# A change to a kernel

A Trainium2 kernel in Tile for eight cores. Each change is traced through the code before it is run; then its result is given, and at the end why.

## The inputs

From the reference program:

~~~python
kernel_name = 'mk_conv_seq_d1_conv_nchw512_372756'
_drawn_inputs = setup_float32
def setup_float32(seed: int = 0):
    np.random.seed(seed)
    _w = jnp.asarray
    def _rec_inputs():
        import jax
        import jax.numpy as jnp
        _gk = jax.random.key(0)
        x = 7.22e-05 + 1 * jax.random.normal(jax.random.fold_in(_gk, 1), (16, 512, 32, 32), jnp.float32)
        return x
    x = _rec_inputs()
    def _L0_conv_setup():
        import jax, jax.numpy as jnp
        import numpy as np
        NUM_GROUPS = 32
        EPS = 1e-06
        NUM_HEADS = 8
        def group_norm32(x, gamma, beta):
            b, c, h, w = x.shape
            xf = x.astype(jnp.float32).reshape(b, NUM_GROUPS, -1)
            mean = xf.mean(axis=-1, keepdims=True)
            var = xf.var(axis=-1, keepdims=True)
            xn = ((xf - mean) * jax.lax.rsqrt(var + EPS)).reshape(b, c, h, w)
            xn = xn * gamma[None, :, None, None] + beta[None, :, None, None]
            return xn.astype(x.dtype)
        key = jax.random.key(0)
        ks = jax.random.split(key, 4)
        b, c, h, w = (16, 512, 32, 32)
        x = jax.random.normal(ks[0], (b, c, h, w), dtype=jnp.float32)
        w_qkv = jax.random.normal(ks[1], (3 * c, c), dtype=jnp.float32) * (1.0 / np.sqrt(c))
        b_qkv = jnp.zeros((3 * c,), dtype=jnp.float32)
        w_proj = jax.random.normal(ks[2], (c, c), dtype=jnp.float32) * (1.0 / np.sqrt(c))
        b_proj = jnp.zeros((c,), dtype=jnp.float32)
        gamma = jnp.ones((c,), dtype=jnp.float32)
        beta = jnp.zeros((c,), dtype=jnp.float32)
        return {'x': x, 'w_qkv': w_qkv, 'b_qkv': b_qkv, 'w_proj': w_proj, 'b_proj': b_proj, 'gamma': gamma, 'beta': beta}
    _L0_conv_all = _L0_conv_setup()
    _L0_conv_in = {k: v for k, v in _L0_conv_all.items() if k in ('w_qkv', 'b_qkv', 'w_proj', 'b_proj', 'gamma', 'beta', )}
    del _L0_conv_all
    return {
        "x": x,
        "L0_conv_w_qkv": _L0_conv_in["w_qkv"],
        "L0_conv_b_qkv": _L0_conv_in["b_qkv"],
        "L0_conv_w_proj": _L0_conv_in["w_proj"],
        "L0_conv_b_proj": _L0_conv_in["b_proj"],
        "L0_conv_gamma": _L0_conv_in["gamma"],
        "L0_conv_beta": _L0_conv_in["beta"],
    }
def setup_float32(seed=0):
    import zlib
    import numpy as np
    out = dict(_drawn_inputs(seed))
    spreads = {'L0_conv_b_qkv': (0.0, 0.1),
     'L0_conv_b_proj': (0.0, 0.1),
     'L0_conv_gamma': (1.0, 0.2),
     'L0_conv_beta': (0.0, 0.1)}
    factors = {}
    for name, (base, spread) in spreads.items():
        noise = np.random.default_rng([zlib.crc32(name.encode()), seed]).standard_normal(out[name].shape)
        drawn = base * np.exp(spread * noise) if base else spread * noise
        out[name] = jnp.asarray(drawn.astype(out[name].dtype))
    for name, factor in factors.items():
        out[name] = (out[name] * factor).astype(out[name].dtype)
    return out
def setup_inputs():
    return {k: jnp.asarray(v).astype(jnp.bfloat16) for k, v in setup_float32(0).items()}
~~~

## The kernel

This version passes the check below.

~~~python
import concourse.bass as bass
import concourse.tile as tile
from concourse import mybir
from concourse.masks import make_identity
from concourse.libnrt import PhysicalAddress
from concourse.kernels.custom_comms.operand import get_peer_info
BF = mybir.dt.bfloat16
F32 = mybir.dt.float32
ACT = mybir.ActivationFunctionType
OP = mybir.AluOpType
ET = mybir.EngineType
L2P = {PhysicalAddress.from_phys(p).to_logical(): PhysicalAddress.from_phys(p) for p in range(128)}
NB = 2
NT = 4
HW = 1024
SCALE = 0.125
CYC = 3
RZ_LO = 1e-30
RZ_HI = 1e30
EPS = 1e-6
KORD = (0, 2, 3, 1)
LAG1 = (14, 14, 14, 14, 14, 14, 13, 13, 12, 11, 10, 9, 8, 6, 4, 2)
SLICES = {0: [(0, 512), (512, 512)], 1: [(0, 512), (512, 256), (768, 256)]}
def input_shard_spec():
    return {"x": (("core_a", "core_b", "hbm"), None, None, None)}
class Step:
    __slots__ = ("b", "si", "n0", "ns", "pair", "ms", "unit")
class Unit:
    __slots__ = ("b", "si", "n0", "ns", "pair", "steps", "idx", "ptiles")
def build_units():
    units = []
    for b in range(NB):
        combos = []
        for si, (n0, ns) in enumerate(SLICES[b]):
            for pair in range(4):
                combos.append((si, n0, ns, pair))
        for si, n0, ns, pair in combos:
            u = Unit()
            u.b, u.si, u.n0, u.ns, u.pair, u.idx = b, si, n0, ns, pair, len(units)
            u.steps = []
            u.ptiles = {}
            units.append(u)
    steps = []
    for u in units:
        per = 512 // u.ns
        for m0 in range(0, 8, per):
            s = Step()
            s.b, s.si, s.n0, s.ns, s.pair, s.unit = u.b, u.si, u.n0, u.ns, u.pair, u
            s.ms = list(range(m0, m0 + per))
            u.steps.append(len(steps))
            steps.append(s)
    return units, steps
def kernel(tc, ins, outs):
    nc = tc.nc
    out = outs[0]
    x, wqkv, bqkv = ins["x"], ins["L0_conv_w_qkv"], ins["L0_conv_b_qkv"]
    wproj, bproj = ins["L0_conv_w_proj"], ins["L0_conv_b_proj"]
    gamma, beta = ins["L0_conv_gamma"], ins["L0_conv_beta"]
    units, steps = build_units()
    pieces = [(b, si, n0, ns) for b in range(NB) for si, (n0, ns) in enumerate(SLICES[b])]
    LAST = pieces[-1][:2]
    parts = [(p[0], p[1], p[3], c0, c1) for p in pieces for c0, c1 in ([(0, 2), (2, 4)] if p[0] == 1 else [(0, 4)])]
    SBLAND = [(1, 1), (1, 2)]
    NEAR = [(1, 2, 3), (4, 5, 6, 7)]
    ALL = [(1, 2, 3, 4, 5, 6, 7)]
    sem_no = {}
    land = {}
    for b, si, ns, c0, c1 in parts:
        for g, ranks in enumerate(NEAR if b == 1 else ALL):
            sem_no[b, si, c0, g] = len(sem_no)
            if (b, si) not in SBLAND:
                land[b, si, c0, g] = nc.dram_tensor(f"land_{b}_{si}_{c0}_{g}", [len(ranks), (c1 - c0) * 128, ns], BF)
    redo = [nc.dram_tensor(f"redo_{b}", [8, 512, HW], BF) for b in range(NB)]
    from contextlib import ExitStack
    with ExitStack() as st:
        def pool(name, bufs=1, **kw):
            return st.enter_context(tc.tile_pool(name=name, bufs=bufs, **kw))
        const = pool("const")
        psS = pool("psS", 3, space=bass.MemoryType.PSUM)
        psM = pool("psM", 2, space=bass.MemoryType.PSUM)
        ppool = pool("ppool", 26)
        work = pool("work", 2)
        opool = pool("opool", 2)
        oopool = pool("oopool", 3)
        otpool = pool("otpool", 3)
        xs = [const.tile([128, NT, HW], BF, name=f"x{b}") for b in range(NB)]
        xn = [const.tile([128, NT, HW], BF, name=f"xn{b}") for b in range(NB)]
        wT = const.tile([128, NT, 1536], BF, name="wT")
        wpT = const.tile([128, NT, 512], BF, name="wpT")
        qk = [[const.tile([128, 2, HW], BF, name=f"qk{b}_{p}") for p in range(4)] for b in range(NB)]
        vv = [[const.tile([128, 8, 65], BF, name=f"v{b}_{m}") for m in range(8)] for b in range(NB)]
        ident = const.tile([128, 128], BF, name="ident")
        gmat = const.tile([128, 128], F32, name="gmat")
        par = const.tile([24, 128], BF, name="par")
        parT = const.tile([128, 24], F32, name="parT")
        gm1 = const.tile([128, 128], F32, name="gm1")
        bvb = const.tile([128, 512], BF, name="bvb")
        rzall = const.tile([128, 128], F32, name="rzall")
        def xsrc(b, t):
            return x[b, t * 128:(t + 1) * 128].rearrange("p h w -> p (h w)")
        for t, h in ((0, 1), (0, 0), (2, 0), (2, 1), (1, 0), (3, 0), (1, 1), (3, 1)):
            nc.sync.dma_start(out=xs[0][:, t, h * 512:(h + 1) * 512], in_=xsrc(0, t)[:, h * 512:(h + 1) * 512])
        nc.gpsimd.dma_start(out=par[0:4], in_=gamma.rearrange("(t p) -> t p", p=128))
        nc.gpsimd.dma_start(out=par[4:8], in_=beta.rearrange("(t p) -> t p", p=128))
        nc.gpsimd.dma_start(out=par[8:12], in_=bproj.rearrange("(t p) -> t p", p=128))
        nc.gpsimd.dma_start(out=par[12:24], in_=bqkv.rearrange("(t p) -> t p", p=128))
        for k in KORD:
            nc.sync.dma_start(out=wT[:, k, 0:1024], in_=wqkv[0:1024, k * 128:(k + 1) * 128], transpose=True)
        for k in range(NT):
            nc.sync.dma_start(out=wT[:, k, 1024:1536], in_=wqkv[1024:1536, k * 128:(k + 1) * 128], transpose=True)
        for k in range(NT):
            nc.sync.dma_start(out=wpT[:, k, :], in_=wproj[:, k * 128:(k + 1) * 128], transpose=True)
        nc.sync.dma_start(out=bvb[:], in_=bqkv[1024:1536].rearrange("(a n) -> a n", a=1).to_broadcast([128, 512]))
        nc.sync.dma_start(out=xs[1][:], in_=x[1].rearrange("(t p) h w -> p t (h w)", p=128))
        st.enter_context(tc.manual_schedule(engines={ET.PE, ET.DVE, ET.Activation, ET.Pool}))
        make_identity(nc, ident[:])
        nc.gpsimd.memset(gmat[:], 1.0 / 16)
        nc.gpsimd.affine_select(out=gmat[:].rearrange("p (g j) -> p g j", j=16), in_=gmat[:].rearrange("p (g j) -> p g j", j=16),
                                pattern=[[-16, 8], [0, 16]], compare_op=OP.is_ge, fill=0.0, base=0, channel_multiplier=1)
        nc.gpsimd.affine_select(out=gmat[:].rearrange("p (g j) -> p g j", j=16), in_=gmat[:].rearrange("p (g j) -> p g j", j=16),
                                pattern=[[16, 8], [0, 16]], compare_op=OP.is_ge, fill=0.0, base=15, channel_multiplier=-1)
        nc.gpsimd.tensor_scalar(gm1[:], gmat[:], 0.25, None, op0=OP.mult)
        for b in range(NB):
            for m in range(8):
                nc.gpsimd.memset(vv[b][m][:, :, 64:65], 1.0)
        def mm_tile(shape, dtype, name):
            return psM.tile(shape, dtype, name=name, tag="mm")
        wm = const.tile([128, 512], BF, name="wm")
        nc.vector.memset(wm[:], 0.0)
        epst = const.tile([128, 1], F32, name="epst")
        nc.vector.memset(epst[:], EPS)
        mhalf = const.tile([128, NT], F32, name="mhalf")
        nc.vector.memset(mhalf[:], -0.5)
        sq = const.tile([128, 1], F32, name="sq")
        nc.scalar.activation(sq[:], epst[:], ACT.Sqrt)
        def warm(n):
            wps = psS.tile([128, 2, 512], F32, name="wps", tag="s")
            for i in range(n):
                nc.tensor.matmul(wps[:, 0], wm[:, 0:128], wm[:], start=True, stop=True)
        gT, bT, bpT, bqT = parT[:, 0:4], parT[:, 4:8], parT[:, 8:12], parT[:, 12:24]
        shift = [const.tile([128, NT], F32, name=f"shift{b}") for b in range(NB)]
        st2s = const.tile([128, NT, 2], F32, name="st2s")
        gain = [const.tile([128, NT], F32, name=f"gain{b}") for b in range(NB)]
        raw = const.tile([128, NT, 5, 3], F32, name="raw")
        def stats0():
            nc.vector.memset(raw[:], 0.0)
            junk = xn[1][:, 0, 0:512]
            for t, h in ((0, 1), (2, 0), (3, 0)):
                src = xs[0][:, t, h * 512:(h + 1) * 512]
                nc.scalar.activation(junk, src, ACT.Identity, scale=1.0 / 256, accum_out=raw[:, t, 4, 1:2])
                nc.scalar.activation(junk, src, ACT.Square, accum_out=raw[:, t, 4, 2:3])
            for c, t, h in ((0, 0, 0), (0, 2, 1), (0, 1, 0), (2, 1, 1), (0, 3, 1)):
                nc.vector.bn_stats(raw[:, t, c:c + 2].rearrange("p a f -> p (a f)"), xs[0][:, t, h * 512:(h + 1) * 512])
            nc.vector.scalar_tensor_tensor(raw[:, :, 0:4, 0], raw[:, :, 0:4, 1], 256.0, raw[:, :, 0:4, 1], op0=OP.mult, op1=OP.mult)
            warm(16)
            gp = mm_tile([128, NT, 5, 3], F32, "gp")
            nc.tensor.matmul(gp[:].rearrange("p t c k -> p (t c k)"), gm1[:], raw[:].rearrange("p t c k -> p (t c k)"), start=True, stop=True)
            ptp = mm_tile([128, 24], BF, "ptp")
            nc.tensor.transpose(ptp[:], par[:], ident[0:24, 0:24])
            var = work.tile([128, NT], F32, name="var")
            gs = work.tile([128, NT, 2], F32, name="gs")
            nc.vector.tensor_reduce(gs[:, :, 0], gp[:, :, :, 1], axis=mybir.AxisListType.X, op=OP.add)
            nc.vector.tensor_reduce(gs[:, :, 1], gp[:, :, :, 0::2], axis=mybir.AxisListType.XY, op=OP.add)
            nc.vector.tensor_tensor(var[:], gs[:, :, 0], gs[:, :, 0], op=OP.mult)
            nc.vector.scalar_tensor_tensor(var[:], gs[:, :, 1], 1.0 / 256, var[:], op0=OP.mult, op1=OP.subtract)
            nc.vector.tensor_scalar(var[:], var[:], 0.0, None, op0=OP.max)
            rstd = work.tile([128, NT], F32, name="rstd")
            nc.scalar.activation(rstd[:], var[:], ACT.Sqrt, bias=epst[:])
            nc.vector.tensor_copy(parT[:], ptp[:])
            warm(5)
            nc.vector.reciprocal(rstd[:], rstd[:])
            nc.vector.tensor_tensor(gain[0][:], gT, rstd[:], op=OP.mult)
            nc.vector.tensor_tensor(shift[0][:], gs[:, :, 0], gain[0][:], op=OP.mult)
            nc.vector.tensor_tensor(shift[0][:], bT, shift[0][:], op=OP.subtract)
        def stat_tiles(b, t):
            bs = work.tile([128, 2, 6], F32, name=f"bs{t}")
            for h in range(2):
                nc.vector.bn_stats(bs[:, h], xs[b][:, t, h * 512:(h + 1) * 512])
            st2 = st2s[:, t]
            nc.vector.bn_aggr(st2, bs[:].rearrange("p a f -> p (a f)"))
            nc.vector.scalar_tensor_tensor(st2[:, 1:2], st2[:, 0:1], st2[:, 0:1], st2[:, 1:2], op0=OP.mult, op1=OP.add)
        def stat_fin(b):
            gp = mm_tile([128, NT, 2], F32, "gp")
            nc.tensor.matmul(gp[:].rearrange("p t k -> p (t k)"), gmat[:], st2s[:].rearrange("p t k -> p (t k)"), start=True, stop=True)
            var = work.tile([128, NT], F32, name="var")
            mean = work.tile([128, NT], F32, name="mean")
            nc.vector.tensor_copy(mean[:], gp[:, :, 0])
            nc.vector.tensor_tensor(var[:], mean[:], mean[:], op=OP.mult)
            nc.vector.tensor_tensor(var[:], gp[:, :, 1], var[:], op=OP.subtract)
            rstd = work.tile([128, NT], F32, name="rstd")
            nc.vector.tensor_scalar(var[:], var[:], 0.0, EPS, op0=OP.max, op1=OP.add)
            nc.gpsimd.tensor_tensor(rstd[:], var[:], mhalf[:], op=OP.pow)
            nc.gpsimd.tensor_tensor(gain[b][:], rstd[:], gT, op=OP.mult)
            nc.gpsimd.tensor_tensor(shift[b][:], mean[:], gain[b][:], op=OP.mult)
            nc.gpsimd.tensor_tensor(shift[b][:], bT, shift[b][:], op=OP.subtract)
        def xnorm(b, t, h=None):
            hs = slice(0, HW) if h is None else slice(h * 512, h * 512 + 512)
            g, f = gain[b][:, t:t + 1], shift[b][:, t:t + 1]
            if b == 0 and t == 1:
                nc.scalar.activation(xn[b][:, t, hs], xs[b][:, t, hs], ACT.Identity, bias=f, scale=g)
            else:
                (nc.gpsimd if b else nc.vector).tensor_scalar(xn[b][:, t, hs], xs[b][:, t, hs], g, f, op0=OP.mult, op1=OP.add)
        stats0()
        for h in range(2):
            for t in KORD:
                xnorm(0, t, h)
        def f_qk(b, pair, which, half):
            def go():
                ps = mm_tile([128, 512], F32, "qkps")
                ot = which * 4 + pair
                for k in KORD:
                    nc.tensor.matmul(ps[:], wT[:, k, ot * 128:(ot + 1) * 128], xn[b][:, k, half * 512:(half + 1) * 512],
                                     start=(k == KORD[0]), stop=(k == KORD[-1]))
                nc.vector.tensor_scalar(qk[b][pair][:, which, half * 512:(half + 1) * 512], ps[:], bqT[:, ot:ot + 1], None, op0=OP.add)
            return go
        def f_v(b, m):
            def go():
                ps = mm_tile([128, 512], F32, "vps")
                for k in range(NT):
                    nc.tensor.matmul(ps[:], xn[b][:, k, m * 128:(m + 1) * 128], wT[:, k, 1024:1536],
                                     start=(k == 0), stop=(k == NT - 1))
                nc.vector.tensor_tensor(vv[b][m][:, :, 0:64], ps[:].rearrange("p (h d) -> p h d", d=64),
                                        bvb[:].rearrange("p (h d) -> p h d", d=64), op=OP.add)
            return go
        o_tiles = {}
        oT_tiles = {}
        avs = {}
        zoff = [0]
        def f_av(u, es):
            nt = u.ns // 128
            ne = len(es)
            groups = [(q, e, j) for q, e in enumerate(es) for j in range(nt)]
            def mm(av, q, e, j, m, start, stop):
                c = (q * nt + j) * 65
                pt, off = u.ptiles[m]
                nc.tensor.matmul(av[:, c:c + 65], pt[:, e, off + j * 128: off + (j + 1) * 128],
                                 vv[u.b][m][:, u.pair * 2 + e, :], start=start, stop=stop)
            def evac(av):
                z0 = zoff[0]
                zoff[0] += ne * nt
                if es[0] == 0:
                    o_tiles[u.idx] = oopool.tile([128, nt, 128], BF, name="o", tag="o")
                rz = rzall[:, z0:z0 + ne * nt].rearrange("p (e n a) -> p e n a", e=ne, a=1)
                avv = av[:, 0:ne * nt * 65].rearrange("p (e n d) -> p e n d", e=ne, d=65)
                nc.vector.reciprocal(rz, avv[:, :, :, 64:65])
                ov = o_tiles[u.idx][:, :, es[0] * 64:(es[-1] + 1) * 64].rearrange("p n (e d) -> p e n d", e=ne)
                nc.vector.tensor_tensor(ov, avv[:, :, :, 0:64], rz.to_broadcast([128, ne, nt, 64]), op=OP.mult)
            def go():
                av = mm_tile([128, 512], F32, "av")
                for g in groups:
                    for m in range(8):
                        mm(av, *g, m, m == 0, m == 7)
                evac(av)
            def tail(between):
                av = mm_tile([128, 512], F32, "av")
                for m0, m1, fn in ((0, 4, between[0]), (4, 6, between[1]), (6, 8, None)):
                    for m in range(m0, m1):
                        for g in groups:
                            mm(av, *g, m, m == 0 and g == groups[0], m == 7 and g == groups[-1])
                    if fn:
                        fn()
                evac(av)
            go.tail = tail
            return go
        def f_tr(u):
            nt = u.ns // 128
            def go():
                key = (u.b, u.si)
                if key not in oT_tiles:
                    oT_tiles[key] = otpool.tile([128, 4, u.ns], BF, name=f"oT{u.ns}", tag="oT")
                tp = mm_tile([128, u.ns], BF, "trps")
                for j in range(nt):
                    nc.tensor.transpose(tp[:, j * 128:(j + 1) * 128], o_tiles[u.idx][:, j], ident[:])
                nc.vector.tensor_copy(oT_tiles[key][:, u.pair], tp[:])
            return go
        y_tiles = {}
        def f_proj(b, si, n0, ns, ct):
            def go():
                key = (b, si)
                if ct == 0:
                    y_tiles[key] = opool.tile([128, NT, ns], BF, name=f"y{ns}", tag="y")
                ps = mm_tile([128, ns], F32, "pjps")
                for k in range(NT):
                    nc.tensor.matmul(ps[:], wpT[:, k, ct * 128:(ct + 1) * 128], oT_tiles[key][:, k], start=(k == 0), stop=(k == NT - 1))
                nc.vector.scalar_tensor_tensor(y_tiles[key][:, ct], ps[:], bpT[:, ct:ct + 1], xs[b][:, ct, n0:n0 + ns], op0=OP.add, op1=OP.add)
                if ct == NT - 1:
                    send(b, si, n0, ns, (2 * b, NT))
                elif b == 1 and ct == 1:
                    send(b, si, n0, ns, (0, 2))
            return go
        for b, si, ns, c0, c1 in parts:
            for g in range(2):
                if (b, si) in SBLAND:
                    land[b, si, c0, g] = const.tile([128, len(NEAR[g]), c1 - c0, ns], BF, name=f"land_{b}_{si}_{c0}_{g}")
        flags = const.tile([1, 8, 16], F32, name="flags")
        cc = st.enter_context(tc.collective(replica_groups=[list(range(8))], shared_outs=[l[:] for l in land.values()] + [r[:] for r in redo] + [flags[:]],
                                            sems=len(sem_no) + 2))
        first = [True]
        outr = out.rearrange("(q b) c h w -> b q c (h w)", b=NB)
        outv = out.rearrange("(q b) (t p) h w -> b p q t (h w)", b=NB, p=128)
        def send(b, si, n0, ns, *halves):
            y = y_tiles[b, si]
            groups = NEAR if b == 1 else ALL
            for arm in tc.SwitchCoreId(engines=[ET.Pool, ET.SP], n=128):
                r = arm.logical % 8
                base = arm.logical - r
                if r != 0:
                    pi = get_peer_info(arm.pa, L2P[base])
                    g = [r in q for q in groups].index(True)
                    i = groups[g].index(r)
                    for c0, c1 in halves:
                        ld = land[b, si, c0, g]
                        cc.remote_dma(ld[:, i] if (b, si) in SBLAND else ld[i].rearrange("(t p) n -> p t n", p=128), y[:, c0:c1],
                                      remote_sem=cc.sems[sem_no[b, si, c0, g]], pid=pi.peer_pid,
                                      routing_id=pi.peer_routing_id, dma_engine_mask=pi.peer_dma_mask)
                else:
                    if first[0]:
                        cc.wait_entry_barrier(synchronizes=[])
                    for c0, c1 in halves:
                        nc.sync.dma_start(out=outv[b][:, 0, c0:c1, n0:n0 + ns], in_=y[:, c0:c1])
                    for c0, c1 in halves:
                        for g, ranks in enumerate(groups):
                            ld = land[b, si, c0, g]
                            tot = sum(bin(get_peer_info(L2P[base + q], arm.pa).peer_dma_mask).count("1") for q in ranks)
                            cc.wait_inc(cc.sems[sem_no[b, si, c0, g]], tot, acquire=[ld[:]])
                            q0, q1 = ranks[0], ranks[-1] + 1
                            if (b, si) in SBLAND:
                                for ct in range(c0, c1):
                                    nc.sync.dma_start(out=outv[b][:, q0:q1, ct, n0:n0 + ns], in_=ld[:, :, ct - c0])
                            else:
                                nc.sync.dma_start(out=outr[b][q0:q1, c0 * 128:c1 * 128, n0:n0 + ns], in_=ld[:])
            first[0] = False
        pre = {}
        def last_pre(cts):
            b, si, n0, ns = pieces[-1]
            if LAST not in y_tiles:
                y_tiles[LAST] = opool.tile([128, NT, ns], BF, name="ylast", tag="y")
            for ct in cts:
                ps2 = mm_tile([128, 2, 256], F32, "pl") if ct == 2 else psS.tile([128, 2, 512], F32, name="pl", tag="s")
                pre[ct] = ps2[:, 0, 0:ns]
                if ct % 2:
                    nc.tensor.matmul(pre[ct], ident[:], xs[b][:, ct, n0:n0 + ns], start=True, stop=False)
                for k in range(3):
                    nc.tensor.matmul(pre[ct], wpT[:, k, ct * 128:(ct + 1) * 128], oT_tiles[LAST][:, k], start=(k == 0 and ct % 2 == 0), stop=False)
        def last_fin():
            b, si, n0, ns = pieces[-1]
            y = y_tiles[LAST]
            for ct in range(NT):
                nc.tensor.matmul(pre[ct], wpT[:, 3, ct * 128:(ct + 1) * 128], oT_tiles[LAST][:, 3], start=False, stop=True)
                if ct % 2:
                    nc.scalar.activation(y[:, ct], pre[ct], ACT.Identity, bias=bpT[:, ct:ct + 1])
                else:
                    nc.vector.scalar_tensor_tensor(y[:, ct], pre[ct], bpT[:, ct:ct + 1], xs[b][:, ct, n0:n0 + ns], op0=OP.add, op1=OP.add)
            send(b, si, n0, ns, (0, 2), (2, 4))
        MM = 0.263
        fill = []
        avq = []
        other = {}
        nsteps = len(steps)
        first_unit = {}
        for u in units:
            first_unit.setdefault((u.b, u.pair), u.steps[0])
        bstart = {0: 0, 1: min(u.steps[0] for u in units if u.b == 1)}
        vdone = [0, 0]
        def add(rel, dl, cost, fn, vb=None, rank=0):
            fill.append([rel, dl, len(fill), cost, fn, vb, rank])
        B1REL = 30
        half1 = {}
        for u in units:
            if u.n0 >= 512:
                half1.setdefault((u.b, u.pair), u.steps[0])
        for b in range(NB):
            for pair in range(4):
                st0 = first_unit[b, pair]
                for half in range(2):
                    for which in (1, 0):
                        if b == 0 and pair == 0 and half == 0:
                            continue
                        dl = half1[b, pair] - 3 if (half == 1 and which == 0) else st0 + 4 * half - 3
                        add(0 if b == 0 else B1REL, dl, 4 * MM, f_qk(b, pair, which, half))
            for m in range(8):
                add(0 if b == 0 else B1REL, bstart[b] + 10 + m, 4 * MM, f_v(b, m), b)
        lastu = {}
        for u in units:
            lastu[u.b, u.si] = u
            end = u.steps[-1] + 1
            nt = u.ns // 128
            n = len(u.steps)
            for es in ([(0, 1)] if nt <= 2 else [(0,), (1,)]):
                i = 4 * len(avq) + 3
                avq.append((end, i + (LAG1[(i - 67) // 4] if i >= 64 else max(16, min(24, 24 - (i - 16) * 8 // 24))), u, f_av(u, es), es[-1] == 1))
        for t in range(NT):
            other.setdefault(12 + 3 * t, []).append(lambda t=t: stat_tiles(1, t))
        other.setdefault(24, []).append(lambda: stat_fin(1))
        for t in range(NT):
            other.setdefault(25, []).append(lambda t=t: xnorm(1, t))
        S = {}
        def emit_qk(s):
            stp = steps[s]
            t = psS.tile([128, 2, 512], F32, name="s", tag="s")
            S[s] = t
            for i, m in enumerate(stp.ms):
                for e in range(2):
                    q = qk[stp.b][stp.pair]
                    nc.tensor.matmul(t[:, e, i * stp.ns:(i + 1) * stp.ns], q[64 * e:64 * e + 64, 1, m * 128:(m + 1) * 128],
                                     q[64 * e:64 * e + 64, 0, stp.n0:stp.n0 + stp.ns], start=True, stop=True)
        def emit_exp(s):
            stp = steps[s]
            p = ppool.tile([128, 2, 512], BF, name="p", tag="p")
            nc.scalar.activation(p[:], S[s][:], ACT.Exp, scale=SCALE)
            for i, m in enumerate(stp.ms):
                stp.unit.ptiles[m] = (p, i * stp.ns)
        PAV = 1.06
        PJ0 = (66, 84)
        future = {}
        for u in units:
            e = max(a[1] for a in avq if a[2] is u)
            future["tr", u.idx] = (e + 2, u.ns // 128 * 0.066)
            if lastu[u.b, u.si] is u:
                for ct in range(4):
                    future["pj", u.b, u.si, ct] = (PJ0[u.si] + 2 * ct if u.b == 0 else e + 4 + CYC * (ct // 2), 4 * MM * u.ns / 512)
        def rate(s):
            items = [(a[1], PAV) for a in avq] + [(f[1], f[3]) for f in fill] + list(future.values())
            items.sort()
            best, w = 0.0, 0.0
            for d, c in items:
                w += c
                best = max(best, w / max(1, (min(d, nsteps) - s) // CYC + 1))
            return best
        later = []
        def emit_av(s):
            _, _, u, fn, last = avq.pop(0)
            later.append((2, fn))
            if last:
                d, c = future.pop(("tr", u.idx))
                add(s + 1, s + CYC, c, f_tr(u), rank=4)
                if lastu[u.b, u.si] is u and (u.b, u.si) != LAST:
                    for ct in range(4):
                        d, c = future.pop(("pj", u.b, u.si, ct))
                        add(s + CYC + 1 + (CYC if u.b and ct > 1 else 0), d if u.b == 0 else s + 2 * CYC + CYC * (ct // 2), c, f_proj(u.b, u.si, u.n0, u.ns, ct), rank=3)
        for which in (1, 0):
            f_qk(0, 0, which, 0)()
        f0 = min((f for f in fill if f[0] <= 0), key=lambda f: (f[1], f[2]))
        fill.remove(f0)
        f0[4]()
        for q in range(CYC):
            emit_qk(q)
        budget = 0.0
        for c0 in range(0, nsteps, CYC):
            cyc = range(c0, min(nsteps, c0 + CYC))
            s = cyc[-1]
            for q in cyc:
                emit_exp(q)
            budget = min(budget, 0.6) + rate(s)
            vready = [v == 8 for v in vdone]
            tr_done = False
            for q in cyc:
                for fn in other.pop(q, []):
                    fn()
            while True:
                cand = [f for f in fill if f[0] <= s and not (f[6] == 4 and tr_done)]
                f = min(cand, key=lambda f: (f[1], f[2])) if cand else None
                a = avq[0] if avq and avq[0][0] <= c0 + 1 and vready[avq[0][2].b] else None
                if f is not None and (f[1] <= s or (budget >= f[3] * 0.5 and not (a and a[1] <= f[1]))):
                    fill.remove(f)
                    if f[5] is not None:
                        vdone[f[5]] += 1
                    later.append((f[6], f[4]))
                    tr_done = tr_done or f[6] == 4
                    budget -= f[3]
                elif a is not None and (a[1] <= s or budget >= PAV / 2):
                    emit_av(s)
                    budget -= PAV
                else:
                    break
            for _, fn in sorted(later, key=lambda it: it[0]):
                fn()
            later.clear()
            for q in range(s + 1, min(nsteps, s + 1 + CYC)):
                emit_qk(q)
        assert len(avq) == 1, (len(avq), fill)
        for f in sorted(fill, key=lambda f: (f[1], f[2])):
            f[4]()
        fill.clear()
        last_pre((0, 2))
        fn = avq[0][3]
        emit_av(nsteps)
        later.clear()
        fn.tail((lambda: last_pre((1,)), None))
        last_pre((3,))
        for f in fill:
            f[4]()
        last_fin()
        g1 = const.tile([128, 128], F32, name="g1")
        g2 = const.tile([128, 128], F32, name="g2")
        gs = const.tile([128, 1], F32, name="gsum")
        ones = const.tile([128, 1], F32, name="ones")
        mine = const.tile([1, 16], F32, name="mine")
        tot = const.tile([1, 1], F32, name="tot")
        toti = const.tile([1, 1], mybir.dt.int32, name="toti")
        nc.vector.memset(ones[:], 1.0)
        nc.vector.tensor_scalar(g1[:], rzall[:], RZ_LO, None, op0=OP.is_ge)
        nc.vector.scalar_tensor_tensor(g2[:], rzall[:], RZ_HI, g1[:], op0=OP.is_le, op1=OP.mult)
        nc.vector.tensor_reduce(gs[:], g2[:], axis=mybir.AxisListType.X, op=OP.add)
        cnt = mm_tile([1, 1], F32, "cnt")
        nc.tensor.matmul(cnt[:], gs[:], ones[:], start=True, stop=True)
        nc.vector.tensor_copy(mine[:], cnt[:].to_broadcast([1, 16]))
        fsem = cc.sems[len(sem_no)]
        inc = cc.remote_dma_broadcast_einops(flags[:], mine[:], remote_sem=fsem, repeat="R p f -> S p R f")
        cc.wait_inc(fsem, inc, acquire=[flags[:]])
        nc.vector.tensor_reduce(tot[:], flags[:, :, 0], axis=mybir.AxisListType.X, op=OP.add)
        nc.vector.tensor_copy(toti[:], tot[:])
        good = nc.values_load(toti[0:1, 0:1])
        def slow(b):
            y = xn[b]
            with tc.For_i(0, HW, 128) as n0:
                oT = otpool.tile([128, 4, 128], BF, name="oTs", tag="oT")
                for pair in range(4):
                    o = oopool.tile([128, 1, 128], BF, name="os", tag="o")
                    qs = work.tile([128, 128], BF, name="qs")
                    nc.vector.tensor_copy(qs[:], qk[b][pair][:, 0, bass.ds(n0, 128)])
                    for e in range(2):
                        h = slice(64 * e, 64 * e + 64)
                        sc = psS.tile([128, 2, 512], F32, name="sc", tag="s")
                        for m in range(2):
                            nc.tensor.matmul(sc[:, m], qs[h], qk[b][pair][h, 1, m * 512:(m + 1) * 512], start=True, stop=True)
                        scf = sc[:].rearrange("p a f -> p (a f)")
                        mx = work.tile([128, 1], F32, name="mx")
                        nc.vector.tensor_reduce(mx[:], scf, axis=mybir.AxisListType.X, op=OP.max)
                        nc.vector.tensor_scalar(mx[:], mx[:], -SCALE, None, op0=OP.mult)
                        p = ppool.tile([128, 2, 512], BF, name="ps", tag="p")
                        pf = p[:].rearrange("p a f -> p (a f)")
                        nc.scalar.activation(pf, scf, ACT.Exp, scale=SCALE, bias=mx[:])
                        pt = mm_tile([128, 8, 128], BF, "pts")
                        for m in range(8):
                            nc.tensor.transpose(pt[:, m], pf[:, m * 128:(m + 1) * 128], ident[:])
                        pts = ppool.tile([128, 8, 128], BF, name="ptsb", tag="p")
                        nc.vector.tensor_copy(pts[:], pt[:])
                        av = mm_tile([128, 512], F32, "avs")
                        for m in range(8):
                            nc.tensor.matmul(av[:, 0:65], pts[:, m], vv[b][m][:, pair * 2 + e, :], start=(m == 0), stop=(m == 7))
                        rz = work.tile([128, 1], F32, name="rzs")
                        nc.vector.reciprocal(rz[:], av[:, 64:65])
                        nc.vector.tensor_scalar(o[:, 0, h], av[:, 0:64], rz[:], None, op0=OP.mult)
                    tp = mm_tile([128, 128], BF, "tps")
                    nc.tensor.transpose(tp[:], o[:, 0], ident[:])
                    nc.vector.tensor_copy(oT[:, pair], tp[:])
                for ct in range(NT):
                    ps = mm_tile([128, 128], F32, "pjs")
                    for k in range(NT):
                        nc.tensor.matmul(ps[:], wpT[:, k, ct * 128:(ct + 1) * 128], oT[:, k], start=(k == 0), stop=(k == NT - 1))
                    nc.vector.scalar_tensor_tensor(y[:, ct, bass.ds(n0, 128)], ps[:], bpT[:, ct:ct + 1], xs[b][:, ct, bass.ds(n0, 128)], op0=OP.add, op1=OP.add)
        def resend():
            recv = cc.sems[len(sem_no) + 1]
            for arm in tc.SwitchCoreId(engines=[ET.Pool, ET.SP], n=128):
                r = arm.logical % 8
                base = arm.logical - r
                if r != 0:
                    pi = get_peer_info(arm.pa, L2P[base])
                    for b in range(NB):
                        cc.remote_dma(redo[b][r].rearrange("(t p) n -> p t n", p=128), xn[b][:], remote_sem=recv, pid=pi.peer_pid,
                                      routing_id=pi.peer_routing_id, dma_engine_mask=pi.peer_dma_mask)
                else:
                    tot_r = sum(bin(get_peer_info(L2P[base + q], arm.pa).peer_dma_mask).count("1") for q in range(1, 8))
                    for b in range(NB):
                        nc.sync.dma_start(out=outv[b][:, 0], in_=xn[b][:])
                    cc.wait_inc(recv, NB * tot_r, acquire=[r_[:] for r_ in redo])
                    for b in range(NB):
                        nc.sync.dma_start(out=outr[b][1:8], in_=redo[b][1:8])
        with tc.If(good != 8 * 128 * 128, preferred_fallthrough_block=False):
            for b in range(NB):
                slow(b)
            resend()
~~~

## The check

Each version is built for the chip and then run in the instruction-level simulator with its race detector on. The run must end, and the outputs must be finite and agree with the reference within bounds. A version can fail by a data race, a semaphore race, a deadlock, NaN or inf, wrong values, a read of memory that it has not written, or a refusal by the build. The simulator fills memory that was never written with NaN and refuses most reads of bytes that still belong to an earlier tile. Tile gives a tile its slot at its first write; tiles of one tag take their slots in the order in which the code first writes them, while other ready work may be reordered; a deadlock over slots is found when the kernel is built.

## Change 1, to the kernel above

~~~diff
--- before.py
+++ after.py
@@ -19,7 +19,7 @@
 RZ_HI = 1e30
 EPS = 1e-6
 KORD = (0, 2, 3, 1)
-LAG1 = (14, 14, 14, 14, 14, 14, 13, 13, 12, 11, 10, 9, 8, 6, 4, 2)
+LAG1 = (14, 14, 14, 14, 14, 14, 12, 10, 10, 11, 10, 9, 8, 6, 4, 2)
 SLICES = {0: [(0, 512), (512, 512)], 1: [(0, 512), (512, 256), (768, 256)]}
 def input_shard_spec():
     return {"x": (("core_a", "core_b", "hbm"), None, None, None)}
@@ -272,6 +272,7 @@
                 for j in range(nt):
                     nc.tensor.transpose(tp[:, j * 128:(j + 1) * 128], o_tiles[u.idx][:, j], ident[:])
                 nc.vector.tensor_copy(oT_tiles[key][:, u.pair], tp[:])
+            go.key = (u.b, u.si)
             return go
         y_tiles = {}
         def f_proj(b, si, n0, ns, ct):
@@ -287,6 +288,7 @@
                     send(b, si, n0, ns, (2 * b, NT))
                 elif b == 1 and ct == 1:
                     send(b, si, n0, ns, (0, 2))
+            go.key = (b, si)
             return go
         for b, si, ns, c0, c1 in parts:
             for g in range(2):
@@ -428,6 +430,9 @@
                 best = max(best, w / max(1, (min(d, nsteps) - s) // CYC + 1))
             return best
         later = []
+        trs = {}
+        def ready(key, s):
+            return len(trs.get(key, [])) == 4 and max(trs[key]) < s
         def emit_av(s):
             _, _, u, fn, last = avq.pop(0)
             later.append((2, fn))
@@ -458,7 +463,7 @@
                 for fn in other.pop(q, []):
                     fn()
             while True:
-                cand = [f for f in fill if f[0] <= s and not (f[6] == 4 and tr_done)]
+                cand = [f for f in fill if f[0] <= s and not (f[6] == 4 and tr_done) and (f[6] != 3 or ready(f[4].key, s))]
                 f = min(cand, key=lambda f: (f[1], f[2])) if cand else None
                 a = avq[0] if avq and avq[0][0] <= c0 + 1 and vready[avq[0][2].b] else None
                 if f is not None and (f[1] <= s or (budget >= f[3] * 0.5 and not (a and a[1] <= f[1]))):
@@ -466,7 +471,9 @@
                     if f[5] is not None:
                         vdone[f[5]] += 1
                     later.append((f[6], f[4]))
-                    tr_done = tr_done or f[6] == 4
+                    if f[6] == 4:
+                        tr_done = True
+                        trs.setdefault(f[4].key, []).append(s)
                     budget -= f[3]
                 elif a is not None and (a[1] <= s or budget >= PAV / 2):
                     emit_av(s)
~~~

### Trace

1. Hunks, in order.
 - `LAG1` entries 6, 7, 8 go from 13, 13, 12 to 12, 10, 10; the length stays 16. This moves AV deadlines, and so the life of tags p, o and mm.
 - `f_tr` sets `go.key = (u.b, u.si)`.
 - `f_proj` sets `go.key = (b, si)`.
 - `trs` and `ready(key, s)` are new host-side names.
 - The `cand` filter adds `(f[6] != 3 or ready(f[4].key, s))`.
 - On choosing a rank-4 entry, `trs` records `s`.
 No new instruction, operand, shape or semaphore appears; only issue order changes.

2. Which deadlines move? Batch 0 gives 8 units of nt=4 with two `es` each: queue entries k=0..15. Batch 1 gives k=16..23 (nt=4) and k=24..31 (nt=2). With `i = 4 * len(avq) + 3`, LAG1 index is k-16, 0 to 15, in range. The changed ones are k=22: 91+12=103, k=23: 95+10=105, k=24: 99+10=109. Neighbours are k=21 at 101 and k=25 at 114. Deadlines stay increasing, and `avq.pop(0)` keeps order anyway.

3. Can an AV read a p tile before its exp? `avq[0][0] <= c0 + 1` still guards. There are 64+32+32 = 128 steps. Unit 11 covers steps 88..95, end 96; unit 12 covers 96..99, end 100. The exps of the whole cycle are emitted before `later` runs, so an end at c0+1 is covered.

4. Does a shorter lag strain the 26 p slots? Step q reuses the slot of q-26. Unit 11's first p (step 88) is wanted at step 114; its second AV is forced at cycle s=107 at the latest. Unit 12's (step 96) is wanted at 122 and is forced by 110. Earlier AVs release slots sooner; the unchanged k=25 is forced by 116 against reuse at 126.

5. Are the new attributes present wherever they are read? In `cand`, `f[4].key` is evaluated only when `f[6] == 3`, and rank 3 is passed only with `f_proj`. In the record, `f[4].key` is read only for `f[6] == 4`, passed only with `f_tr`. Both set `key` before returning. `f_qk` and `f_v` keep rank 0. `trs` is created before the loop. No host error.

6. Does `ready` count correctly? Each (b, si) has four pairs, hence four units and four transposes, so for each piece that gets rank 3 projections (all but LAST) length 4 is reached exactly once. `max(trs[key]) < s` demands an earlier cycle. This matters because `later` is sorted by rank: rank 3 projections are issued before rank 4 transposes in one cycle. A projection chosen in the cycle of its last transpose would read an unwritten quarter of oT.

7. Can the new lags bunch units, so that this matters? A hand run of the budget from s=98, taking a budget near zero there:
 - s=98 issues k=20, k=21; s=101 k=22; s=104 k=23 and the last q half.
 - s=107: rate about 2.28, so k=24 and k=25 both go out, with unit 11's transpose.
 - s=110: projections 0,1 of (1,0), whose last transpose was at 107, and unit 12's transpose. s=113: projections 2,3 and unit 13's transpose.
 - s=116: rate about 2.27, budget about 2.5: k=26 and k=27 together. Projections of (1,1) get release 120, deadline 122.
 - s=119: unit 14's transpose, k=28. `tr_done` holds unit 15's transpose back.
 - s=122: unit 15's transpose, k=29. The projections are due, but `max(trs) = 122` is not below 122, so they are withheld.
 - s=125: ready; four projections, unit 16's transpose, k=30.
 - s=127: unit 17's transpose.
 So the gate is what closes the read that bunching would expose. The starting budget is an estimate.

8. Does withholding a projection hang the selection loop? Candidates are filtered before `min`, so an unready one does not block an AV or transpose behind it. It is filtered again next cycle. Nothing spins: each pass removes something or breaks.

9. What of entries left for the drain, which has no gate? `for f in sorted(fill, key=...)` goes by deadline. k=27 is forced by s=122 (deadline 120), so unit 15's transpose has deadline at most 125, while projections of (1,1) have deadline AV s+6 or later, later than the transpose's s+3. Transposes thus precede projections in the drain. Units 16..18 are also drained before `last_pre`, which reads oT pairs 0..2.

10. Does `assert len(avq) == 1` hold? k=30 has end 124 and deadline 127, so it is issued by c0=126. k=31 has end 128, and 128 <= 127 is false, so exactly one stays.

11. Tag o has three slots; can an evacuation need a slot whose transpose comes later? Unit u needs the transpose of unit u-3. In step 7: unit 17 at 122 needs unit 14's (119); unit 18 at 125 needs unit 15's (122); unit 16 at 119 needs unit 13's (113); unit 15 at 116 needs unit 12's (110). Unit 19 comes after the drain. Had unit 18 shared a cycle with unit 15's transpose, its evacuation would be issued ahead of that transpose. The end test 124 <= c0+1 keeps unit 18 out before s=125, and unit 15's transpose is one of at most two pending from 116, so 122 is its latest there. If k=27 slipped to 119 beside k=26, that transpose would move to 125; the computed budget leaves about 0.4 after issuing both at 116, so that slip is not indicated.

12. Tags oT and y. oT has three slots: (1,0) is finished at 113, (1,1) and LAST fit beside it. y has two: (1,1) first written at 125, LAST after the drain, (1,0) before both. A projection held until 125 still keeps ct in order 0,1,2,3, since deadline and insertion order decide, so `ct == 0` creates y before use and the sends at ct 1 and 3 follow their writes.

13. Sends and semaphores: order stays (0,0), (0,1), (1,0), (1,1), LAST; each `sem_no[b, si, c0, g]` is used once, and `wait_inc` totals are untouched. The PSUM final stage sees the same pl, av and pl order, with one mm slot for pl 2 and one for av.

14. Weighing. The riskiest new ordering is projection (1,1) against unit 15's transpose, closed by `max(trs[key]) < s`. The o rotation near s=125 is the one place resting on an estimated budget; the hand run leaves it ordered. No fault follows from the printed lines, so the forecast is a pass.

Verdict before the run: it passes the check (chance of passing: 87 in 100).

### Result

The version passed the check.

## Why change 1 passed

A near version read memory that it had not written, or went out of bounds:

~~~text
concourse.bass_interp.WorkerFailure: Worker process crashed during simulation: 1 (exit code 1), 3 (exit code 1), 5 (exit code 1), 6 (exit code 1), 7 (exit code 1)
Worker 1 raised RuntimeError: Attempt to read data for sbuf tensor oT256_2741 (id: 199) accessed memory that's potentially conflicting with
- oT512_756 (line 270, id: 104)
(The other workers' errors are in this exception's `raised`, and on stderr.)
~~~

From that version to this one:

~~~diff
--- before.py
+++ after.py
@@ -273,4 +273,5 @@
                     nc.tensor.transpose(tp[:, j * 128:(j + 1) * 128], o_tiles[u.idx][:, j], ident[:])
                 nc.vector.tensor_copy(oT_tiles[key][:, u.pair], tp[:])
+            go.key = (u.b, u.si)
             return go
         y_tiles = {}
@@ -288,4 +289,5 @@
                 elif b == 1 and ct == 1:
                     send(b, si, n0, ns, (0, 2))
+            go.key = (b, si)
             return go
         for b, si, ns, c0, c1 in parts:
@@ -429,4 +431,7 @@
             return best
         later = []
+        trs = {}
+        def ready(key, s):
+            return len(trs.get(key, [])) == 4 and max(trs[key]) < s
         def emit_av(s):
             _, _, u, fn, last = avq.pop(0)
@@ -459,5 +464,5 @@
                     fn()
             while True:
-                cand = [f for f in fill if f[0] <= s and not (f[6] == 4 and tr_done)]
+                cand = [f for f in fill if f[0] <= s and not (f[6] == 4 and tr_done) and (f[6] != 3 or ready(f[4].key, s))]
                 f = min(cand, key=lambda f: (f[1], f[2])) if cand else None
                 a = avq[0] if avq and avq[0][0] <= c0 + 1 and vready[avq[0][2].b] else None
@@ -467,5 +472,7 @@
                         vdone[f[5]] += 1
                     later.append((f[6], f[4]))
-                    tr_done = tr_done or f[6] == 4
+                    if f[6] == 4:
+                        tr_done = True
+                        trs.setdefault(f[4].key, []).append(s)
                     budget -= f[3]
                 elif a is not None and (a[1] <= s or budget >= PAV / 2):
~~~

Within one cycle the issue order comes from `sorted(later, key=lambda it: it[0])`: `f_proj` has rank 3 and `f_tr` rank 4. A projection picked in the same cycle as its piece's last transpose is therefore issued first and reads a quarter of `oT_tiles[key]` that is not yet written. With the earlier AV deadlines this becomes reachable: `tr_done` lets out one transpose per cycle, so two units whose AVs go out together push the second transpose back a cycle, onto the projections' deadline.

`len(trs.get(key, [])) == 4 and max(trs[key]) < s` in `ready`, applied in `cand`, keeps projections out until all four transposes were chosen in an earlier cycle.

The near version has the same `LAG1` and lacks only that gate and its bookkeeping. Its run stopped on a read of an `oT256` tile whose bytes still belonged to an `oT512` tile. Tag `oT` has three slots, so the fourth piece, (1, 1), takes over the slot of one of the three earlier pieces, all 512 wide. The message names neither piece; (1, 1) is likely, since it is the only 256-wide piece projected through `f_proj`.

The deciding rules are the rank sort in the code and the check's refusal of bytes belonging to an earlier tile. The kernel before the change had the same sort without a gate; its longer lags kept the two apart.

On a chip. No chip run of this version is shown, and a pass in the simulator leaves that open.

The trace in hindsight. The forecast was right. Steps 6 and 7 decided it: the rank order, then the hand run that puts unit 15's transpose and the first (1, 1) projections in the cycle ending at 122.

Step 7 is false in "Projections of (1,1) get release 120, deadline 122": with the AV at s=116 that holds for ct 0 and 1 only; ct 2 and 3 get release 123 and deadline 125.

The rates and budgets in steps 7 and 11 rested on an estimated starting budget. The pass settles that the o-slot rotation does not deadlock in this build; the near run supports the collision but does not print its cycle.

To carry over. When deadlines in a host-side scheduler are moved, check whether a consumer and its last producer can be picked in one cycle, and whether the cycle's sort issues the producer first; if not, look for a gate that requires the producer in an earlier cycle.
